# A change to a kernel

A Trainium2 kernel in Tile for eight cores. Each change is traced through the code before it is run; then its result is given, and at the end why.

## The reference

~~~python
import numpy as np
import jax
import jax.numpy as jnp
def _softmax(x, axis=-1):
    return jax.nn.softmax(x, axis=axis)
def _gelu(x):
    return jax.nn.gelu(x, approximate=True)
def _silu(x):
    return jax.nn.silu(x)
def _sigmoid(x):
    return jax.nn.sigmoid(x)
def _layernorm(x, axis=-1, eps=1e-05):
    m = jnp.mean(x, axis=axis, keepdims=True)
    v = jnp.var(x, axis=axis, keepdims=True)
    return (x - m) / jnp.sqrt(v + eps)
def _scatter_add(tgt, idx, src, axis=0):
    return tgt.at[idx].add(src)
def _segment_sum(src, seg, n):
    return jax.ops.segment_sum(src, seg, n)
kernel_name = 'mk_seq_postln_d1_jaxref_r4_0ffbc5'
def setup_float32(seed: int=0):
    np.random.seed(seed)
    _w = jnp.asarray
    def _L0_attn_setup():
        import math
        import jax, jax.numpy as jnp
        import numpy as np
        NUM_HEAD = 16
        EMB = 512
        HEAD_DIM = EMB // NUM_HEAD
        B, T = (2, 512)
        def get_slopes(n):
            start = 2 ** (-2 ** (-(math.log2(n) - 3)))
            return np.array([start * start ** i for i in range(n)], dtype=np.float32)
        key = jax.random.key(0)
        ks = jax.random.split(key, 5)
        x = jax.random.normal(ks[0], (B, T, EMB), jnp.float32)
        def w(k, scale=0.02):
            return jax.random.normal(k, (EMB, EMB), jnp.float32) * scale
        return {'x': x, 'Wq': w(ks[1]), 'bq': jnp.zeros((EMB,), jnp.float32), 'Wk': w(ks[2]), 'bk': jnp.zeros((EMB,), jnp.float32), 'Wv': w(ks[3]), 'bv': jnp.zeros((EMB,), jnp.float32), 'Wo': w(ks[4], scale=0.02 / math.sqrt(24)), 'bo': jnp.zeros((EMB,), jnp.float32)}
    _L0_attn_in = _L0_attn_setup()
    def _L0_ffn_setup():
        import jax, jax.numpy as jnp
        import numpy as np
        D_MODEL = 512
        D_FF = 2048
        N_EXPERTS = 4
        B, S = (2, 512)
        key = jax.random.key(0)
        ks = jax.random.split(key, 6)
        scale = 0.02
        return {'hidden_states': jax.random.normal(ks[0], (B, S, D_MODEL), dtype=jnp.float32), 'Wr': jax.random.normal(ks[1], (D_MODEL, N_EXPERTS), dtype=jnp.float32) * scale, 'br': jnp.zeros((N_EXPERTS,), dtype=jnp.float32), 'Wg': jax.random.normal(ks[2], (N_EXPERTS, D_MODEL, D_FF), dtype=jnp.float32) * scale, 'Wu': jax.random.normal(ks[3], (N_EXPERTS, D_MODEL, D_FF), dtype=jnp.float32) * scale, 'Wd': jax.random.normal(ks[4], (N_EXPERTS, D_FF, D_MODEL), dtype=jnp.float32) * scale}
    _L0_ffn_in = _L0_ffn_setup()
    _d = {'L0_attn_x': _L0_attn_in['x'], 'L0_attn_Wq': _L0_attn_in['Wq'], 'L0_attn_bq': _L0_attn_in['bq'], 'L0_attn_Wk': _L0_attn_in['Wk'], 'L0_attn_bk': _L0_attn_in['bk'], 'L0_attn_Wv': _L0_attn_in['Wv'], 'L0_attn_bv': _L0_attn_in['bv'], 'L0_attn_Wo': _L0_attn_in['Wo'], 'L0_attn_bo': _L0_attn_in['bo'], 'L0_ffn_Wr': _L0_ffn_in['Wr'], 'L0_ffn_br': _L0_ffn_in['br'], 'L0_ffn_Wg': _L0_ffn_in['Wg'], 'L0_ffn_Wu': _L0_ffn_in['Wu'], 'L0_ffn_Wd': _L0_ffn_in['Wd']}
    _x0 = _d['L0_attn_x']
    _d['L0_attn_x'] = jax.random.normal(jax.random.fold_in(jax.random.key(0), 1), (4, 512, 512), dtype=_x0.dtype)
    del _x0
    return _d
def reference_float32(L0_attn_x, L0_attn_Wq, L0_attn_bq, L0_attn_Wk, L0_attn_bk, L0_attn_Wv, L0_attn_bv, L0_attn_Wo, L0_attn_bo, L0_ffn_Wr, L0_ffn_br, L0_ffn_Wg, L0_ffn_Wu, L0_ffn_Wd):
    def _L0_attn_ref(x, Wq, bq, Wk, bk, Wv, bv, Wo, bo):
        import math
        import jax, jax.numpy as jnp
        import numpy as np
        NUM_HEAD = 16
        EMB = 512
        HEAD_DIM = EMB // NUM_HEAD
        B, T = (2, 512)
        def get_slopes(n):
            start = 2 ** (-2 ** (-(math.log2(n) - 3)))
            return np.array([start * start ** i for i in range(n)], dtype=np.float32)
        Bx, Tx, C = x.shape
        slopes = jnp.asarray(get_slopes(NUM_HEAD))
        def split_heads(y):
            return y.reshape(Bx, Tx, NUM_HEAD, HEAD_DIM).transpose(0, 2, 1, 3)
        q = split_heads(x @ Wq + bq)
        k = split_heads(x @ Wk + bk)
        v = split_heads(x @ Wv + bv)
        attn = jnp.einsum('bhqd,bhkd->bhqk', q, k) / jnp.sqrt(jnp.float32(HEAD_DIM))
        alibi = -slopes[:, None, None] * (Tx - 1 - jnp.arange(Tx, dtype=jnp.float32))[None, None, :]
        attn = attn + alibi
        causal = jnp.tril(jnp.ones((Tx, Tx), dtype=bool))[None, None]
        attn = jnp.where(causal, attn, jnp.finfo(jnp.float32).min)
        p = jax.nn.softmax(attn, axis=-1)
        out = jnp.einsum('bhqk,bhkd->bhqd', p, v).transpose(0, 2, 1, 3).reshape(Bx, Tx, C)
        return out @ Wo + bo
    def _L0_ffn_ref(hidden_states, Wr, br, Wg, Wu, Wd):
        import jax, jax.numpy as jnp
        import numpy as np
        D_MODEL = 512
        D_FF = 2048
        N_EXPERTS = 4
        B, S = (2, 512)
        b, s, d = hidden_states.shape
        x = hidden_states.reshape(-1, d)
        logits = x @ Wr + br
        probs = jax.nn.softmax(logits, axis=-1)
        top_w, top_idx = jax.lax.top_k(probs, 1)
        g = jnp.einsum('td,edf->tef', x, Wg)
        u = jnp.einsum('td,edf->tef', x, Wu)
        h = jax.nn.silu(g) * u
        y = jnp.einsum('tef,efd->ted', h, Wd)
        sel = jnp.take_along_axis(y, top_idx[:, :, None], axis=1)[:, 0]
        out = sel * top_w
        return out.reshape(b, s, d)
    x = L0_attn_x
    x = _layernorm(x + _L0_attn_ref(x, L0_attn_Wq, L0_attn_bq, L0_attn_Wk, L0_attn_bk, L0_attn_Wv, L0_attn_bv, L0_attn_Wo, L0_attn_bo), axis=-1)
    x = _layernorm(x + _L0_ffn_ref(x, L0_ffn_Wr, L0_ffn_br, L0_ffn_Wg, L0_ffn_Wu, L0_ffn_Wd), axis=-1)
    return x
_drawn_inputs = setup_float32
def setup_float32(seed=0):
    import zlib
    import numpy as np
    out = dict(_drawn_inputs(seed))
    spreads = {'L0_attn_bq': (0.0, 0.8),
     'L0_attn_bk': (0.0, 0.8),
     'L0_attn_bv': (0.0, 0.8),
     'L0_attn_bo': (0.0, 0.1),
     'L0_ffn_br': (0.0, 0.394)}
    factors = {'L0_attn_Wq': 8.0, 'L0_attn_Wk': 8.0, 'L0_attn_Wv': 4.601, 'L0_attn_Wo': 3.733}
    for name, (base, spread) in spreads.items():
        noise = np.random.default_rng([zlib.crc32(name.encode()), seed]).standard_normal(out[name].shape)
        drawn = base * np.exp(spread * noise) if base else spread * noise
        out[name] = jnp.asarray(drawn.astype(out[name].dtype))
    for name, factor in factors.items():
        out[name] = (out[name] * factor).astype(out[name].dtype)
    return out
def setup_inputs():
    return {k: jnp.asarray(v).astype(jnp.bfloat16) for k, v in setup_float32(0).items()}
def reference(**inputs):
    out = reference_float32(**{k: v.astype(jnp.float32) for k, v in inputs.items()})
    return jax.tree.map(lambda v: v.astype(jnp.bfloat16), out)
~~~

## The kernel

This version passes the check below.

~~~python
import math
import numpy as np
import ml_dtypes
import concourse.bass as bass
from concourse import mybir
from concourse.libnrt import (
    PhysicalAddress,
    get_dma_mask_from_physical,
    logical_to_physical_core_id,
)
from concourse.kernels.custom_comms.operand import DstId, remote_transfer
BF = mybir.dt.bfloat16
F32 = mybir.dt.float32
I32 = mybir.dt.int32
I16 = mybir.dt.int16
ALU = mybir.AluOpType
ACTF = mybir.ActivationFunctionType
AX = mybir.AxisListType
NEG = -1e30
FILL = (0, 0, 0, 0)
SLOPES = np.array([2.0 ** (-0.5 * (h + 1)) for h in range(16)], dtype=np.float32)
def input_shard_spec():
    return {
        "L0_attn_x": (("core_a", "core_b"), None, None),
        "L0_ffn_Wg": (None, None, "hbm"),
        "L0_ffn_Wu": (None, None, "hbm"),
        "L0_ffn_Wd": (None, "hbm", None),
    }
def _tile_of(c, t):
    return c if t == 0 else 3 - c
def _consts():
    base = np.zeros((2, 128, 768), np.float32)
    kaug = np.zeros((2, 128, 512), np.float32)
    p = np.arange(128)
    cm = np.zeros((2, 128, 256), np.float32)
    for c in range(2):
        order = [c, 1 - c, 3 - c, 2 + c]
        kpos = np.concatenate([t * 128 + p for t in order])
        for t, off, nk in ((0, 0, 256), (1, 256, 512)):
            q = _tile_of(c, t) * 128 + p
            k = kpos[:nk] if t == 0 else kpos.reshape(4, 128)[[0, 2, 1, 3]].reshape(-1)
            base[c, :, off : off + nk] = np.where(
                k[None, :] <= q[:, None], (k[None, :] - 256).astype(np.float32), NEG
            )
        ma = np.zeros(512)
        mb = np.zeros(512)
        if c == 0:
            ma[128:256] = NEG
        else:
            mb[384:512] = NEG
        for j in range(4):
            for r, v in enumerate((kpos - 256.0, np.ones(512), ma, mb)):
                kaug[c, 32 * j + r] = v
    tri = (p[:, None] < p[None, :]).astype(np.float32)
    e0 = np.zeros((128, 128))
    e0[0] = 1.0
    e01 = np.zeros((128, 128))
    e01[0:2] = 1.0
    offr = np.zeros((128, 8))
    offr[0] = np.tile([0.0, -512.0, 512.0, -1024.0], 2)
    offr[1] = np.tile([0.0, 1.0, 0.0, 1.0], 2)
    cst = np.concatenate([tri, np.ones((128, 128)), NEG * (p[:, None] > p[None, :]), e0, e01, offr], axis=1)
    fc = np.zeros((128, 64), np.float32)
    fc[:, 0:8] = np.tile([4.0, 3.0, 2.0, 1.0], 2)
    fc[:, 16:24] = np.tile([1.0, -1.0, 1.0, -1.0], 2)
    fc[:, 48] = -0.5
    for g in range(4):
        fc[:, 49 + g] = 1.0 / (math.sqrt(32.0) * SLOPES[4 * g + p // 32])
    fc[:, 24:32] = 128.0 * np.arange(8)[None, :] + p[:, None]
    iota = np.tile(np.arange(1024, dtype=np.int16)[None, :], (128, 1))
    b = ml_dtypes.bfloat16
    return base.astype(b), kaug.astype(b), cst.astype(b), fc, iota
def _phys(arm, r):
    return logical_to_physical_core_id(arm.logical - arm.logical % 8 + r, arm.node_id_4, trn_type="TRN2")
def _send(tcc, arm, jobs):
    transfers = []
    for r, mask, sem, src, dst in jobs:
        ph = _phys(arm, r)
        pa = PhysicalAddress.from_phys(ph)
        m = get_dma_mask_from_physical(arm.pa.phys, ph) & mask
        transfers.append(
            remote_transfer(
                dst_ids=[DstId(rid=pa.rid, pnc=pa.pnc)],
                dma_engine_mask=m,
                remote_sem=sem.sem,
                src=src,
                dst=dst,
            )
        )
    tcc.remote_dma_fused(transfers)
def kernel(tc, ins, outs):
    nc = tc.nc
    out = outs[0]
    x = ins["L0_attn_x"]
    Pool = mybir.EngineType.Pool
    ALL8 = [list(range(8))]
    d = {k.replace("L0_attn_", "").replace("L0_ffn_", ""): v for k, v in ins.items()}
    base_np, kaug_np, cst_np, fc_np, iota_np = _consts()
    base_d = nc.inline_tensor(base_np, name="c_base")
    kaug_d = nc.inline_tensor(kaug_np, name="c_kaug")
    ident_d = nc.inline_tensor(np.eye(128).astype(ml_dtypes.bfloat16), name="c_ident")
    cst_d = nc.inline_tensor(cst_np, name="c_cst")
    fc_d = nc.inline_tensor(fc_np, name="c_fc")
    iota_d = nc.inline_tensor(iota_np, name="c_iota")
    with tc.sbuf_pool(name="sb", bufs=1) as sb, tc.sbuf_pool(name="wk", bufs=2) as wk, tc.psum_pool(
        name="ps", bufs=1
    ) as ps, tc.manual_schedule(engines={mybir.EngineType.PE, mybir.EngineType.Activation, mybir.EngineType.DVE, mybir.EngineType.SP}):
        def S(shape, dt, name, tag=None):
            return sb.tile(shape, dt, name=name, tag=tag or name)
        rings = {}
        for tag, n in (("s", 2), ("t", 4), ("o", 2)):
            rings[tag] = [ps.tile([128, 512], F32, name=f"bank_{tag}{i}", tag=f"bank_{tag}{i}") for i in range(n)]
        def P(tag, dt=F32):
            bank = rings[tag].pop(0)
            rings[tag].append(bank)
            return bank if dt == F32 else bank[:].bitcast(BF)
        zt = S([128, 512], BF, "zt")
        nc.vector.memset(zt[:], 0.0)
        brow = S([128, 1032], BF, "brow")
        nc.vector.memset(brow[:], 0.0)
        def warm(n):
            for _ in range(n):
                bank = P("t")
                nc.tensor.matmul(bank[:], lhsT=zt[:, 0:128], rhs=zt[:], start=True, stop=True)
        for bank in rings["s"] + rings["o"] + rings["t"]:
            nc.tensor.matmul(bank[:], lhsT=zt[:, 0:128], rhs=zt[:], start=True, stop=True)
        ident_t = S([128, 128], BF, "ident")
        nc.scalar.dma_start(out=ident_t[:], in_=ident_d[:, :])
        ident = ident_t[:]
        wkk = S([128, 4, 512], BF, "wkk")
        nc.scalar.dma_start(out=wkk[:], in_=d["Wk"].rearrange("(k p) n -> p k n", p=128))
        wr = S([128, 4, 4], BF, "wr")
        pid_sp = nc.sync.partition_id()
        c = pid_sp % 2
        first_sp = pid_sp == 0
        xs = S([128, 2, 512], BF, "xs")
        for i, tl in enumerate((c, 3 - c)):
            nc.sync.dma_start(out=xs[:, i, :], in_=x[0, bass.ds(tl * 128, 128), :])
        bqk = S([128, 2, 4], BF, "bqk")
        nc.sync.dma_start(out=bqk[:, 1, :], in_=d["bk"].rearrange("(g p) -> p g", p=128))
        nc.sync.dma_start(out=bqk[:, 0, :], in_=d["bq"].rearrange("(g p) -> p g", p=128))
        fcs = S([128, 64], F32, "fcs")
        nc.scalar.dma_start(out=fcs[:], in_=fc_d[:, :])
        wq = S([128, 4, 512], BF, "wq")
        nc.sync.dma_start(out=wq[:], in_=d["Wq"].rearrange("(k p) n -> p k n", p=128))
        base = S([128, 768], BF, "base")
        nc.sync.dma_start(out=base[:], in_=base_d[bass.ds(c, 1), :, :].rearrange("o p n -> (o p) n"))
        wv = S([128, 4, 512], BF, "wv")
        nc.sync.dma_start(out=wv[:], in_=d["Wv"].rearrange("(k p) n -> p k n", p=128))
        cst = S([128, 648], BF, "cst")
        nc.sync.dma_start(out=cst[:], in_=cst_d[:, :])
        nc.gpsimd.dma_start(out=brow[0:1, 0:512], in_=d["bv"].rearrange("(o n) -> o n", o=1))
        qaugt = S([128, 4, 2, 128], BF, "qaugt")
        qaugm = [qaugt[:, g] for g in range(4)]
        kaug = S([128, 512], BF, "kaug")
        nc.sync.dma_start(out=kaug[:], in_=kaug_d[bass.ds(c, 1), :, :].rearrange("o p n -> (o p) n"))
        nc.gpsimd.dma_start(out=brow[0:1, 512:1024], in_=d["bo"].rearrange("(o n) -> o n", o=1))
        for i in range(2):
            nc.gpsimd.dma_start(
                out=brow[0:1, 1024 + 4 * i : 1028 + 4 * i], in_=d["br"].rearrange("(o n) -> o n", o=1)
            )
        nc.sync.dma_start(out=wr[:], in_=d["Wr"].rearrange("(k p) n -> p k n", p=128))
        KO = S([128, 4, 256], BF, "KO")
        KP = S([128, 4, 256], BF, "KP")
        XO = S([128, 2, 512], BF, "XO")
        gate = S([1, 64], BF, "gate")
        wo = S([128, 4, 512], BF, "wo")
        iota = S([128, 1024], I16, "iota")
        wg, wu, wd = [], [], []
        for e in range(4):
            wgu = S([128, 2, 4, 1024], BF, f"wgu{e}")
            wg.append(wgu[:, 0])
            wu.append(wgu[:, 1])
            wd.append(S([128, 8, 512], BF, f"wd{e}"))
        def load_gu(r, hf):
            for e in (2 * r, 2 * r + 1):
                for w, src in ((wg[e], d["Wg"]), (wu[e], d["Wu"])):
                    nc.sync.dma_start(
                        out=w[:, :, 512 * hf : 512 * hf + 512],
                        in_=src[e, :, 512 * hf : 512 * hf + 512].rearrange("(k p) n -> p k n", p=128),
                    )
        def load_d(r):
            for e in (2 * r, 2 * r + 1):
                nc.sync.dma_start(out=wd[e][:], in_=d["Wd"][e].rearrange("(f p) n -> p f n", p=128))
        def load_first():
            nc.sync.dma_start(out=gate[0:1, 0:32], in_=VP[0:1, 0, 0, 0:32])
            nc.sync.dma_start(out=wo[:], in_=d["Wo"].rearrange("(k p) n -> p k n", p=128))
            nc.sync.dma_start(out=iota[:], in_=iota_d[:, :])
            load_gu(0, 0)
            load_gu(1, 0)
            load_gu(0, 1)
        def load_second():
            nc.sync.dma_start(out=gate[0:1, 32:64], in_=XO[0:1, 0, 0:32])
            load_gu(1, 1)
            load_d(0)
            load_d(1)
        tri = cst[:, 0:128]
        ones = cst[:, 128:256]
        msk = cst[:, 256:384]
        e0 = cst[:, 384:512]
        e01 = cst[:, 512:640]
        offr = cst[:, 640:648]
        QTz = [S([128, 4, 256], BF, f"QTz{g}") for g in range(4)]
        for g in range(4):
            nc.vector.memset(QTz[g][:].rearrange("p j n -> p (j n)"), 0.0)
        nc.vector.memset(qaugt[:].rearrange("p g t n -> p (g t n)"), 0.0)
        nc.vector.memset(qaugt[:].rearrange("p g t (j n) -> p (g t j) n", n=32)[:, :, 0:1], 1.0)
        for t in range(2):
            nc.vector.memset(
                qaugt[:, :, t, :].rearrange("p g (j n) -> p g j n", n=32)[:, :, :, 2 + t : 3 + t], 1.0
            )
        bf32 = S([128, 2, 4], F32, "bf32")
        nc.vector.tensor_copy(out=bf32[:, 1, :], in_=bqk[:, 1, :])
        nc.vector.tensor_tensor(out=bf32[:, 0, :], in0=bqk[:, 0, :], in1=fcs[:, 49:53], op=ALU.mult)
        VO = S([128, 2, 16, 33], BF, "VO")
        VP = S([128, 2, 16, 33], BF, "VP")
        nc.vector.memset(VO[:, :, :, 32:33], 1.0)
        xT = S([128, 4, 256], BF, "xT")
        for half in range(2):
            pt = P("o", BF)
            for q in range(4):
                k, i = 2 * half + q // 2, q % 2
                nc.tensor.transpose(pt[:, 128 * q : 128 * q + 128], xs[:, i, 128 * k : 128 * k + 128], ident)
            dst = xT[:, 2 * half : 2 * half + 2, :].rearrange("p k n -> p (k n)")
            if half == 0:
                nc.scalar.copy(out=dst, in_=pt[:, 0:512])
            else:
                nc.vector.tensor_copy(out=dst, in_=pt[:, 0:512])
        QT = [S([128, 256], BF, f"QT{g}") for g in range(4)]
        def kblk(g, sl):
            return (KP if sl % 2 else KO)[:, g, 128 * (sl // 2) : 128 * (sl // 2) + 128]
        def vblk(sl, h):
            return (VP if sl % 2 else VO)[:, sl // 2, h, :]
        def kproj(g):
            pk = P("t")
            for k in range(4):
                nc.tensor.matmul(
                    pk[:, 0:256], lhsT=wkk[:, k, 128 * g : 128 * g + 128], rhs=xT[:, k, :], start=k == 0, stop=k == 3
                )
            if g % 2 == 0:
                nc.scalar.activation(
                    out=KO[:, g, :], in_=pk[:, 0:256], func=ACTF.Identity, bias=bf32[:, 1, g : g + 1], scale=1.0
                )
            else:
                nc.vector.tensor_scalar(
                    out=KO[:, g, :], in0=pk[:, 0:256], scalar1=bf32[:, 1, g : g + 1], scalar2=None, op0=ALU.add
                )
        def qproj(g):
            pq = P("t")
            for k in range(4):
                nc.tensor.matmul(
                    pq[:, 0:256], lhsT=wq[:, k, 128 * g : 128 * g + 128], rhs=xT[:, k, :], start=k == 0, stop=k == 3
                )
            qb = bf32[:, 0, g : g + 1]
            qs = fcs[:, 49 + g : 50 + g]
            if g == 0:
                nc.vector.tensor_scalar(
                    out=QT[g][:], in0=pq[:, 0:256], scalar1=qs, scalar2=qb, op0=ALU.mult, op1=ALU.add
                )
                for j in range(4):
                    r = slice(32 * j, 32 * j + 32)
                    if j < 2:
                        nc.scalar.activation(
                            out=QTz[g][r, j, :], in_=pq[r, 0:256], func=ACTF.Identity, bias=bf32[r, 0, g : g + 1],
                            scale=fcs[r, 49 + g : 50 + g],
                        )
                    else:
                        nc.vector.tensor_copy(out=QTz[g][r, j, :], in_=QT[g][r, :])
            else:
                nc.scalar.activation(out=QT[g][:], in_=pq[:, 0:256], func=ACTF.Identity, bias=qb, scale=qs)
                for j in range(4):
                    r = slice(32 * j, 32 * j + 32)
                    nc.gpsimd.tensor_copy(out=QTz[g][r, j, :], in_=QT[g][r, :])
        def vproj(i):
            pv = P("t")
            for k in range(4):
                nc.tensor.matmul(
                    pv[:], lhsT=xT[:, k, 128 * i : 128 * i + 128], rhs=wv[:, k, :], start=k == 0, stop=False
                )
            nc.tensor.matmul(pv[:], lhsT=e0, rhs=brow[:, 0:512], start=False, stop=True)
            nc.scalar.copy(out=VO[:, i, :, 0:32], in_=pv[:].rearrange("p (h e) -> p h e", e=32))
        def smax(g, j, t):
            n, o = ((256, 0), (512, 256))[t]
            r = slice(32 * j, 32 * j + 32)
            pa = P("s")
            q = slice(128 * t, 128 * t + 128)
            m = n // 2
            lh = QTz[g][:, j, q]
            if FILL[g] and t == 0:
                nc.tensor.matmul(
                    pa[:, 0 : FILL[g]], lhsT=zt[:, 0:128], rhs=zt[:, 0 : FILL[g]], start=True, stop=True
                )
            for n2, kk in enumerate((KO, KP)):
                rh = kk[:, g, 0:m]
                nc.tensor.matmul(pa[:, m * n2 : m * n2 + m], lhsT=lh, rhs=rh, start=n2 == 0, stop=n2 == 1)
            junk = wk.tile([128, 512], BF, name="junk", tag="junk", bufs=4)
            nc.vector.tensor_tensor_reduce(
                out=junk[:, 0:n], in0=pa[:, 0:n], in1=base[:, o : o + n], scale=-1.0,
                scalar=3e38, op0=ALU.add, op1=ALU.min, accum_out=qaugm[g][:, t, 32 * j + 1 : 32 * j + 2],
            )
        qa = [None] * 4
        def augT(g):
            pt = P("o", BF)
            for t in range(2):
                nc.tensor.transpose(pt[:, 128 * t : 128 * t + 128], qaugm[g][:, t, :], ident)
            qa[g] = S([128, 256], BF, f"qa{g}")
            if g == 3:
                nc.vector.tensor_copy(out=qa[g][:], in_=pt[:, 0:256])
            else:
                nc.scalar.copy(out=qa[g][:], in_=pt[:, 0:256])
        EX = {}
        def expo(g, u):
            banks = [P("t") for _ in range(4)]
            for b2 in range(2):
                bl = 2 * u + b2
                kb = slice(128 * bl, 128 * bl + 128)
                w = 256 if u == 0 else 128
                qs = slice(256 - w, 256)
                for src, lh in ((QT[g], kblk(g, bl)), (qa[g], kaug[:, kb])):
                    for j in range(4):
                        r = slice(32 * j, 32 * j + 32)
                        nc.tensor.matmul(
                            banks[j][:, w * b2 : w * b2 + w], lhsT=lh[r], rhs=src[r, qs],
                            start=(b2 == 0 and src is QT[g]), stop=False,
                        )
            for j in range(4):
                nc.tensor.matmul(banks[j][:, 0:128], lhsT=ident, rhs=msk, start=False, stop=True)
            for j in range(4):
                n = 512 if u == 0 else 256
                e = wk.tile([128, n], BF, name=f"e{u}", tag=f"e{u}", bufs=8)
                nc.scalar.activation(out=e[:], in_=banks[j][:, 0:n], func=ACTF.Exp, scale=float(SLOPES[4 * g + j]))
                EX[g, u, j] = e
        OT = S([128, 4, 2, 128], BF, "OT")
        ON = {}
        def pv(g, ts=(0, 1)):
            po = P("o")
            pov = po[:, 0:264].rearrange("p (t j e) -> p t j e", t=2, e=33)
            for j in range(4):
                h = 4 * g + j
                e0, e1 = EX[g, 0, j], EX[g, 1, j]
                parts = (
                    ((e0[:, 0:128], 0), (e0[:, 256:384], 1)),
                    ((e0[:, 128:256], 0), (e0[:, 384:512], 1), (e1[:, 0:128], 2), (e1[:, 128:256], 3)),
                )
                for t in ts:
                    for n, (lh, bl) in enumerate(parts[t]):
                        nc.tensor.matmul(
                            pov[:, t, j, :], lhsT=lh, rhs=vblk(bl, h), start=n == 0, stop=n == len(parts[t]) - 1
                        )
            w = slice(ts[0], ts[-1] + 1)
            n = len(ts)
            rec = wk.tile([128, 2, 4, 1], F32, name="rec", tag="rec")
            nc.vector.reciprocal(out=rec[:, w], in_=pov[:, w, :, 32:33])
            on = wk.tile([128, 2, 4, 32], BF, name="on", tag="on")
            nc.vector.tensor_tensor(
                out=on[:, w], in0=pov[:, w, :, 0:32], in1=rec[:, w].to_broadcast([128, n, 4, 32]), op=ALU.mult
            )
            ON[g] = on
        def pvB(g, ts=(0, 1)):
            on = ON[g]
            pt = P("o", BF)
            for t in ts:
                nc.tensor.transpose(
                    pt[:, 128 * t : 128 * t + 128], on[:, t].rearrange("p j e -> p (j e)"), ident
                )
            a, b = 128 * ts[0], 128 * ts[-1] + 128
            dst = OT[:, g].rearrange("p t n -> p (t n)")[:, a:b]
            if g < 2:
                nc.scalar.copy(out=dst, in_=pt[:, a:b])
            else:
                nc.vector.tensor_copy(out=dst, in_=pt[:, a:b])
        pw = {}
        def wo_part(gs, last=False, ts=(0, 1)):
            for t in ts:
                if t not in pw:
                    pw[t] = P("s")
                    nc.tensor.matmul(pw[t][:], lhsT=e0, rhs=brow[:, 512:1024], start=True, stop=False)
                    nc.tensor.matmul(pw[t][:], lhsT=ident, rhs=xs[:, t, :], start=False, stop=False)
                for g in gs:
                    nc.tensor.matmul(
                        pw[t][:], lhsT=OT[:, g, t, :], rhs=wo[:, g, :], start=False, stop=last and g == gs[-1]
                    )
        def inter(g, **others):
            for i in range(8):
                smax(g, i // 2, i % 2)
                for f in others.get(f"u{i}", ()):
                    f()
        L = lambda f, *a: (lambda: f(*a))
        s_all, t_all, o_all = list(rings["s"]), list(rings["t"]), list(rings["o"])
        rings["s"] = s_all + [o_all[1]]
        rings["o"] = [o_all[0]]
        t5 = []
        with tc.collective(
            replica_groups=ALL8, shared_outs=[KP[:], VP[:]], sems=3, alternate_barrier_sems=True
        ) as cc:
            for h2 in range(2):
                kproj(2 * h2)
                kproj(2 * h2 + 1)
                hs = slice(2 * h2, 2 * h2 + 2)
                for arm in tc.SwitchCoreId([Pool], n=512):
                    rank = arm.logical % 8
                    _send(cc, arm, [(rank ^ 1, 0xFFFF, cc.sems[h2], KO[:, hs], KP[:, hs])])
            cc.wait_inc(cc.sems[0], 16, acquire=[KP[:, 0:2]])
            cc.wait_inc(cc.sems[1], 16, acquire=[KP[:, 2:4]])
            qproj(0)
            def send_v():
                for arm in tc.SwitchCoreId([Pool], n=512):
                    rank = arm.logical % 8
                    _send(cc, arm, [(rank ^ 1, 0xFFFF, cc.sems[2], VO[:], VP[:])])
                cc.wait_inc(cc.sems[2], 16, acquire=[VP[:]])
            inter(0, u1=[L(qproj, 1)], u3=[L(vproj, 0)], u5=[L(qproj, 2)])
            inter(
                1, u0=[L(vproj, 1), send_v], u2=[L(augT, 0), lambda: rings["t"].extend(t5)],
                u3=[L(expo, 0, 0)], u5=[L(qproj, 3)],
            )
        load_first()
        for g in (2, 3):
            inter(
                g, u1=[L(expo, g - 2, 1)], u2=[L(augT, g - 1)], u4=[L(expo, g - 1, 0)], u5=[L(pv, g - 2)],
                u7=[L(pvB, g - 2)],
            )
        expo(2, 1)
        rings["s"], rings["t"], rings["o"] = s_all, t_all, o_all
        augT(3)
        pv(2)
        expo(3, 0)
        pvB(2)
        wo_part([0, 1])
        expo(3, 1)
        pv(3, (0,))
        wo_part([2])
        pvB(3, (0,))
        pv(3, (1,))
        warm(1)
        wo_part([3], True, (0,))
        def lst(r):
            st = wk.tile([128, 6], F32, name="st", tag="st")
            nc.vector.bn_stats(out=st[:], in_=r)
            return st
        def lrs(st):
            mv = wk.tile([128, 2], F32, name="mv", tag="mv")
            rs = wk.tile([128, 2], F32, name="rs", tag="rs")
            nc.vector.bn_aggr(out=mv[:], in_=st[:])
            nc.vector.tensor_scalar(out=rs[:, 1:2], in0=mv[:, 1:2], scalar1=1e-5, scalar2=None, op0=ALU.add)
            nc.gpsimd.tensor_tensor(out=rs[:, 0:1], in0=rs[:, 1:2], in1=fcs[:, 48:49], op=ALU.pow)
            return mv, rs
        def lapply(dst, r, mv, rs):
            nc.vector.tensor_scalar(
                out=dst, in0=r, scalar1=mv[:, 0:1], scalar2=rs[:, 0:1], op0=ALU.subtract, op1=ALU.mult
            )
        def lapply_act(dst, r, mv, rs):
            nb = wk.tile([128, 1], F32, name="nb", tag="nb")
            nc.vector.scalar_tensor_tensor(
                out=nb[:], in0=mv[:, 0:1], scalar=-1.0, in1=rs[:, 0:1], op0=ALU.mult, op1=ALU.mult
            )
            nc.scalar.activation(out=dst, in_=r, func=ACTF.Identity, bias=nb[:], scale=rs[:, 0:1])
        first_act = nc.scalar.partition_id() == 0
        x1 = S([128, 2, 512], BF, "x1")
        stA = lst(pw[0][:])
        pvB(3, (1,))
        warm(1)
        mrA = lrs(stA)
        wo_part([3], True, (1,))
        stB = lst(pw[1][:])
        warm(5)
        mx = S([128, 4, 1], F32, "mx")
        nmx = S([128, 2, 1], F32, "nmx")
        sc = S([128, 4, 4], F32, "sc")
        sm = S([128, 4, 1], F32, "sm")
        oh = S([128, 4, 4], F32, "oh")
        ohs = S([128, 4, 4], BF, "ohs")
        pj = S([128, 4, 4], F32, "pj")
        ps_ = S([128, 4, 1], F32, "ps_")
        ex = S([128, 2, 4], F32, "ex")
        tw = S([128, 2, 1], F32, "tw")
        cnt = S([1, 4], I32, "cnt")
        Pm = [S([128, 4, 512], BF, f"Pm{r}") for r in range(2)]
        XT = S([128, 4, 4, 128], BF, "XT", "wq")
        XPs = [x1[:, 0, :], x1[:, 1, :], XO[:, 0, :], XO[:, 1, :]]
        pl = P("o")
        pr = P("o")
        def ra(i, act):
            pt = P("t", BF)
            for k in range(4):
                nc.tensor.transpose(pt[:, 128 * k : 128 * k + 128], XPs[i][:, 128 * k : 128 * k + 128], ident)
            dst = XT[:, i].rearrange("p k n -> p (k n)")
            if act:
                nc.scalar.copy(out=dst, in_=pt[:, 0:512])
            else:
                nc.vector.tensor_copy(out=dst, in_=pt[:, 0:512])
        def rl(i):
            o = pl[:, 4 * i : 4 * i + 4]
            nc.tensor.matmul(o, lhsT=e0, rhs=brow[:, 1024:1028], start=True, stop=False)
            for k in range(4):
                nc.tensor.matmul(o, lhsT=XT[:, i, k, :], rhs=wr[:, k, :], start=False, stop=k == 3)
        def rb(*ii):
            plv = pl[:, 0:16].rearrange("p (i e) -> p i e", e=4)
            w = slice(ii[0], ii[-1] + 1)
            n = len(ii)
            nc.vector.tensor_reduce(out=mx[:, w], in_=plv[:, w], axis=AX.X, op=ALU.max)
            for i in ii:
                nc.vector.scalar_tensor_tensor(
                    out=sc[:, i, :], in0=plv[:, i, :], scalar=mx[:, i], in1=fcs[:, 0:4], op0=ALU.is_equal, op1=ALU.mult
                )
            nc.vector.tensor_reduce(out=sm[:, w], in_=sc[:, w], axis=AX.X, op=ALU.max)
            nc.vector.tensor_tensor(
                out=ohs[:, w], in0=sc[:, w], in1=sm[:, w].to_broadcast([128, n, 4]), op=ALU.is_equal
            )
            for i in ii:
                nc.vector.scalar_tensor_tensor(
                    out=oh[:, i, :], in0=sc[:, i, :], scalar=sm[:, i], in1=fcs[:, 16:20], op0=ALU.is_equal, op1=ALU.mult
                )
            for i in ii:
                if i < 2:
                    nc.vector.tensor_scalar(out=nmx[:, i], in0=mx[:, i], scalar1=-1.0, scalar2=None, op0=ALU.mult)
        def rc(i):
            o = pr[:, 4 * i : 4 * i + 4]
            nc.tensor.matmul(o, lhsT=e01, rhs=offr[:, 0:4], start=True, stop=False)
            for i2 in range(i):
                nc.tensor.matmul(o, lhsT=ones, rhs=ohs[:, i2, :], start=False, stop=False)
            nc.tensor.matmul(o, lhsT=tri, rhs=ohs[:, i, :], start=False, stop=True)
        def rd(i):
            nc.vector.tensor_tensor_reduce(
                out=pj[:, i, :], in0=pr[:, 4 * i : 4 * i + 4], in1=oh[:, i, :], scale=1.0, scalar=0.0,
                op0=ALU.mult, op1=ALU.add, accum_out=ps_[:, i],
            )
        def rp(i, r):
            nc.vector.tensor_scalar(
                out=Pm[r][:, i, :], in0=iota[:, 512 * r : 512 * r + 512], scalar1=ps_[:, i], scalar2=None,
                op0=ALU.is_equal,
            )
        with tc.collective(replica_groups=ALL8, shared_outs=[XO[:]], sems=2, alternate_barrier_sems=True) as cc:
            def send_x1(t):
                for arm in tc.SwitchCoreId([Pool], n=512):
                    rank = arm.logical % 8
                    _send(cc, arm, [(rank ^ 1, 0xFFFF, cc.sems[t], x1[:, t], XO[:, t])])
            lapply_act(x1[:, 0, :], pw[0][:], *mrA)
            send_x1(0)
            mrB = lrs(stB)
            lapply(x1[:, 1, :], pw[1][:], *mrB)
            send_x1(1)
            for t in range(2):
                cc.wait_inc(cc.sems[t], 16, acquire=[XO[:, t]])
        ra(0, True)
        ra(1, True)
        warm(1)
        rl(0)
        rl(1)
        rb(0, 1)
        warm(2)
        ra(2, True)
        rc(0)
        rc(1)
        rd(0)
        rd(1)
        rl(2)
        rp(0, 0)
        warm(1)
        rb(2)
        ra(3, True)
        for i in range(2):
            nc.scalar.activation(
                out=ex[:, i, :], in_=pl[:, 4 * i : 4 * i + 4], func=ACTF.Exp, bias=nmx[:, i], accum_out=tw[:, i]
            )
        dum = S([128, 1], F32, "dum")
        nc.scalar.activation(out=dum[:], in_=fcs[:, 48:49], func=ACTF.Silu)
        load_second()
        warm(1)
        rc(2)
        rl(3)
        rp(1, 0)
        rd(2)
        rb(3)
        warm(3)
        pc = P("t")
        for i in range(4):
            nc.tensor.matmul(pc[:, 0:4], lhsT=ones, rhs=ohs[:, i, :], start=i == 0, stop=i == 3)
        rc(3)
        rp(2, 0)
        nc.vector.tensor_scalar(out=cnt[:], in0=pc[0:1, 0:4], scalar1=1.0, scalar2=None, op0=ALU.max)
        rd(3)
        rp(3, 0)
        psh = S([128, 4, 1], BF, "psh")
        psl = S([128, 4, 1], BF, "psl")
        nc.vector.tensor_copy(out=psh[:], in_=ps_[:])
        nc.vector.tensor_tensor(out=psl[:], in0=ps_[:], in1=psh[:], op=ALU.subtract)
        for i in range(4):
            rp(i, 1)
        nc.vector.reciprocal(out=tw[:], in_=tw[:])
        warm(3)
        srs = {}
        def load_counts(*es):
            ns = [
                nc.values_load(
                    cnt[0:1, e : e + 1], engines=(mybir.EngineType.PE,), min_val=1, max_val=512,
                    skip_runtime_bounds_check_because="a count of at most 512 tokens, clamped to at least 1",
                )
                for e in es
            ]
            for e in es:
                srs[e] = nc.tensor.shape_register(e)
            nc.tensor.move_shape(
                [srs[e] for e in es], [[(1 if e % 2 == 0 else -1, n)] for e, n in zip(es, ns)]
            )
        def view(ap, e):
            v = ap[:, 0:512] if e % 2 == 0 else ap[:, 511::-1]
            return v.shape_from_register(srs[e])
        PTt = [S([128, 2, 512], BF, f"PT{b}", f"QTz{b}") for b in range(4)]
        PT = [PTt[b // 2][:, b % 2, :] for b in range(8)]
        Xs = [[S([128, 512], BF, f"Xs{r}{k}", None) for k in range(4)] for r in range(2)]
        Y = [[None] * 4, [None] * 4]
        YS = [None, None]
        H = [[None] * 8, [None] * 8]
        def permute(r):
            for k in range(4):
                px = P("s" if k < 2 else "o")
                for e in (2 * r, 2 * r + 1):
                    for i in range(4):
                        nc.tensor.matmul(
                            view(px, e),
                            lhsT=XPs[i][:, 128 * k : 128 * k + 128],
                            rhs=view(Pm[r][:, i, :], e),
                            start=i == 0,
                            stop=i == 3,
                        )
                if k % 2 == 0:
                    nc.scalar.copy(out=Xs[r][k][:], in_=px[:])
                else:
                    nc.vector.tensor_copy(out=Xs[r][k][:], in_=px[:])
        posr = S([128, 512], I16, "posr")
        def pos_rows():
            pz = P("o")
            for i in range(4):
                for n, part in enumerate((psh, psl)):
                    nc.tensor.matmul(
                        pz[:, 128 * i : 128 * i + 128], lhsT=part[:, i].to_broadcast([128, 128]), rhs=ident,
                        start=n == 0, stop=n == 1,
                    )
            nc.vector.tensor_copy(out=posr[:], in_=pz[:])
        def ptrans(r, b):
            n = 4 * r + b
            nc.vector.tensor_scalar(
                out=PT[n], in0=posr[:], scalar1=fcs[:, 24 + n : 25 + n], scalar2=None, op0=ALU.is_equal
            )
        def gu(r, f):
            pg = P("s")
            pu = P("t")
            for e in (2 * r, 2 * r + 1):
                for pp, w in ((pg, wg[e]), (pu, wu[e])):
                    for k in range(4):
                        nc.tensor.matmul(
                            view(pp, e), lhsT=w[:, k, 128 * f : 128 * f + 128], rhs=view(Xs[r][k], e),
                            start=k == 0, stop=k == 3,
                        )
            sg = wk.tile([128, 512], BF, name="sg", tag="sg")
            nc.scalar.activation(out=sg[:], in_=pg[:], func=ACTF.Silu)
            H[r][f] = wk.tile([128, 512], BF, name="H", tag=f"e{1 - r}", bufs=8)
            nc.vector.tensor_tensor(out=H[r][f][:], in0=pu[:], in1=sg[:], op=ALU.mult)
        Yt = [
            [S([128, 2, 512], BF, f"Y{r}{h2}", f"Y0{h2}" if r == 0 else ("KO", "KP")[h2]) for h2 in range(2)]
            for r in range(2)
        ]
        def down(r, qs=range(4)):
            for q in qs:
                py = P("o")
                for e in (2 * r, 2 * r + 1):
                    for f in range(8):
                        nc.tensor.matmul(
                            view(py, e), lhsT=wd[e][:, f, 128 * q : 128 * q + 128], rhs=view(H[r][f], e),
                            start=f == 0, stop=f == 7,
                        )
                Y[r][q] = Yt[r][q // 2][:, q % 2, :]
                if q % 2 == 0:
                    nc.scalar.copy(out=Y[r][q], in_=py[:])
                else:
                    nc.vector.tensor_copy(out=Y[r][q], in_=py[:])
        def ytrans(r):
            YS[r] = S([128, 4, 512], BF, f"YS{r}", f"Pm{r}")
            for b in range(4):
                pt = P("s" if b < 2 else "o", BF)
                for q in range(4):
                    nc.tensor.transpose(
                        pt[:, 128 * q : 128 * q + 128], Y[r][q][:, 128 * b : 128 * b + 128], ident
                    )
                if b % 2 == 0:
                    nc.scalar.copy(out=YS[r][:, b, :], in_=pt[:, 0:512])
                else:
                    nc.vector.tensor_copy(out=YS[r][:, b, :], in_=pt[:, 0:512])
        load_counts(0, 1)
        permute(0)
        load_counts(2, 3)
        permute(1)
        pos_rows()
        for f2 in range(0, 8, 2):
            for r in range(2):
                for f in (f2, f2 + 1):
                    gu(r, f)
                    ptrans(r, f // 2) if f % 2 else None
        Z = S([128, 2, 4, 2, 512], BF, "Z", "wgu0")
        nc.gpsimd.memset(Z[:].rearrange("p a b i n -> p (a b i n)").bitcast(F32), 0.0)
        down(0)
        down(1, (0,))
        ytrans(0)
        down(1, (1, 2, 3))
        up = {}
        def unperm_a(i):
            up[i] = P("t")
            for b in range(4):
                nc.tensor.matmul(
                    up[i][:], lhsT=PT[b][:, 128 * i : 128 * i + 128], rhs=YS[0][:, b, :], start=b == 0, stop=False
                )
        unperm_a(2)
        unperm_a(0)
        ytrans(1)
        unperm_a(3)
        ysend = S([128, 2, 512], BF, "ysend", "xs")
        R = S([128, 2, 512], BF, "R", "wv")
        u0 = S([128, 2, 512], F32, "u0", "wkk")
        fin = S([128, 2, 512], BF, "fin")
        def unperm(i):
            for b in range(4):
                nc.tensor.matmul(
                    up[i][:], lhsT=PT[4 + b][:, 128 * i : 128 * i + 128], rhs=YS[1][:, b, :],
                    start=False, stop=b == 3,
                )
            if i >= 2:
                nc.scalar.copy(out=ysend[:, i - 2, :], in_=up[i][:])
        def own(i):
            nc.vector.scalar_tensor_tensor(
                out=u0[:, i, :], in0=up[i][:], scalar=tw[:, i], in1=x1[:, i, :], op0=ALU.mult, op1=ALU.add
            )
        with tc.collective(replica_groups=ALL8, shared_outs=[R[:]], sems=2, alternate_barrier_sems=True) as cc:
            for t in range(2):
                unperm(2 + t)
                for arm in tc.SwitchCoreId([Pool], n=512):
                    rank = arm.logical % 8
                    _send(cc, arm, [(rank ^ 1, 0xFFFF, cc.sems[t], ysend[:, t], R[:, t])])
                if t == 0:
                    unperm(0)
                    own(0)
            unperm_a(1)
            unperm(1)
            for t in range(2):
                cc.wait_inc(cc.sems[t], 16, acquire=[R[:, t]])
        with tc.collective(replica_groups=ALL8, shared_outs=[Z[:]], sems=4, alternate_barrier_sems=True) as cc:
            rt = [wk.tile([128, 512], F32, name=f"r{t}", tag=f"r{t}", bufs=1) for t in range(2)]
            def resid(t):
                nc.vector.scalar_tensor_tensor(
                    out=rt[t][:], in0=R[:, t, :], scalar=tw[:, t], in1=u0[:, t, :], op0=ALU.mult, op1=ALU.add
                )
            def send_z(t):
                for arm in tc.SwitchCoreId([Pool], n=512):
                    rank = arm.logical % 8
                    b, c_ = rank // 2, rank % 2
                    dst = Z[:, t, b, c_ if t == 0 else 1 - c_, :]
                    _send(cc, arm, [(0, 0xFFFF, cc.sems[2 * t + b // 2], fin[:, t], dst)])
            def wait_z(t):
                for arm in tc.SwitchCoreId([Pool], n=512):
                    if arm.logical % 8 == 0:
                        for bb in range(2):
                            cc.wait_inc(
                                cc.sems[2 * t + bb], 64 if bb == 0 else 32, acquire=[Z[:, t, 2 * bb : 2 * bb + 2]]
                            )
            def outs_z(t):
                for b in range(4):
                    eng, first = ((nc.sync, first_sp), (nc.scalar, first_act))[b % 2]
                    eng.dma_start(
                        out=out[b, 256 * t : 256 * t + 256, :].rearrange("(i p) n -> p i n", p=128),
                        in_=Z[:, t, b],
                        cond=first,
                    )
            resid(0)
            m0 = lrs(lst(rt[0][:]))
            own(1)
            lapply(fin[:, 0, :], rt[0][:], *m0)
            send_z(0)
            resid(1)
            m1 = lrs(lst(rt[1][:]))
            lapply(fin[:, 1, :], rt[1][:], *m1)
            wait_z(0)
            outs_z(0)
            send_z(1)
            wait_z(1)
        outs_z(1)
~~~

## The check

Each version is built for the chip and then run in the instruction-level simulator with its race detector on. The run must end, and the outputs must be finite and agree with the reference within bounds. A version can fail by a data race, a semaphore race, a deadlock, NaN or inf, wrong values, a read of memory that it has not written, or a refusal by the build. The simulator fills memory that was never written with NaN and refuses most reads of bytes that still belong to an earlier tile. Tile gives a tile its slot at its first write; tiles of one tag take their slots in the order in which the code first writes them, while other ready work may be reordered; a deadlock over slots is found when the kernel is built.

## Change 1, to the kernel above

~~~diff
--- before.py
+++ after.py
@@ -309,20 +309,22 @@
             else:
                 nc.scalar.copy(out=qa[g][:], in_=pt[:, 0:256])
         EX = {}
-        def expo(g, u):
-            banks = [P("t") for _ in range(4)]
+        def expo_qk(g, u, banks, which):
+            w = 256 if u == 0 else 128
+            qs = slice(256 - w, 256)
             for b2 in range(2):
                 bl = 2 * u + b2
                 kb = slice(128 * bl, 128 * bl + 128)
-                w = 256 if u == 0 else 128
-                qs = slice(256 - w, 256)
-                for src, lh in ((QT[g], kblk(g, bl)), (qa[g], kaug[:, kb])):
+                pairs = {"q": (QT[g], kblk(g, bl)), "a": (qa[g], kaug[:, kb])}
+                for n in which:
+                    src, lh = pairs[n]
                     for j in range(4):
                         r = slice(32 * j, 32 * j + 32)
                         nc.tensor.matmul(
                             banks[j][:, w * b2 : w * b2 + w], lhsT=lh[r], rhs=src[r, qs],
-                            start=(b2 == 0 and src is QT[g]), stop=False,
+                            start=(b2 == 0 and n == "q"), stop=False,
                         )
+        def expo_end(g, u, banks):
             for j in range(4):
                 nc.tensor.matmul(banks[j][:, 0:128], lhsT=ident, rhs=msk, start=False, stop=True)
             for j in range(4):
@@ -330,10 +332,14 @@
                 e = wk.tile([128, n], BF, name=f"e{u}", tag=f"e{u}", bufs=8)
                 nc.scalar.activation(out=e[:], in_=banks[j][:, 0:n], func=ACTF.Exp, scale=float(SLOPES[4 * g + j]))
                 EX[g, u, j] = e
+        def expo(g, u, banks=None):
+            banks = banks or [P("t") for _ in range(4)]
+            expo_qk(g, u, banks, "qa")
+            expo_end(g, u, banks)
         OT = S([128, 4, 2, 128], BF, "OT")
         ON = {}
-        def pv(g, ts=(0, 1)):
-            po = P("o")
+        def pv(g, ts=(0, 1), po=None):
+            po = po or P("o")
             pov = po[:, 0:264].rearrange("p (t j e) -> p t j e", t=2, e=33)
             for j in range(4):
                 h = 4 * g + j
@@ -356,9 +362,9 @@
                 out=on[:, w], in0=pov[:, w, :, 0:32], in1=rec[:, w].to_broadcast([128, n, 4, 32]), op=ALU.mult
             )
             ON[g] = on
-        def pvB(g, ts=(0, 1)):
+        def pvB(g, ts=(0, 1), pt=None):
             on = ON[g]
-            pt = P("o", BF)
+            pt = P("o", BF) if pt is None else pt[:].bitcast(BF)
             for t in ts:
                 nc.tensor.transpose(
                     pt[:, 128 * t : 128 * t + 128], on[:, t].rearrange("p j e -> p (j e)"), ident
@@ -369,17 +375,6 @@
                 nc.scalar.copy(out=dst, in_=pt[:, a:b])
             else:
                 nc.vector.tensor_copy(out=dst, in_=pt[:, a:b])
-        pw = {}
-        def wo_part(gs, last=False, ts=(0, 1)):
-            for t in ts:
-                if t not in pw:
-                    pw[t] = P("s")
-                    nc.tensor.matmul(pw[t][:], lhsT=e0, rhs=brow[:, 512:1024], start=True, stop=False)
-                    nc.tensor.matmul(pw[t][:], lhsT=ident, rhs=xs[:, t, :], start=False, stop=False)
-                for g in gs:
-                    nc.tensor.matmul(
-                        pw[t][:], lhsT=OT[:, g, t, :], rhs=wo[:, g, :], start=False, stop=last and g == gs[-1]
-                    )
         def inter(g, **others):
             for i in range(8):
                 smax(g, i // 2, i % 2)
@@ -420,19 +415,39 @@
                 u7=[L(pvB, g - 2)],
             )
         expo(2, 1)
+        augT(3)
         rings["s"], rings["t"], rings["o"] = s_all, t_all, o_all
-        augT(3)
-        pv(2)
-        expo(3, 0)
-        pvB(2)
-        wo_part([0, 1])
-        expo(3, 1)
-        pv(3, (0,))
-        wo_part([2])
-        pvB(3, (0,))
-        pv(3, (1,))
-        warm(1)
-        wo_part([3], True, (0,))
+        s0, s1 = s_all
+        o0, o1 = o_all
+        t0, t1, t2, t3 = t_all
+        b30 = [s0, s1, o1, t0]
+        expo_qk(3, 0, b30, "q")
+        expo_qk(3, 0, b30, "a")
+        expo_end(3, 0, b30)
+        expo(3, 1, [t1, t2, t3, o0])
+        pv(2, po=s0)
+        pw = {0: s1, 1: o1}
+        def wo_start(t):
+            nc.tensor.matmul(pw[t][:], lhsT=e0, rhs=brow[:, 512:1024], start=True, stop=False)
+            nc.tensor.matmul(pw[t][:], lhsT=ident, rhs=xs[:, t, :], start=False, stop=False)
+        def wo_mm(t, *gs):
+            for g in gs:
+                nc.tensor.matmul(pw[t][:], lhsT=OT[:, g, t, :], rhs=wo[:, g, :], start=False, stop=g == 3)
+        wo_start(0)
+        wo_mm(0, 0)
+        wo_start(1)
+        pvB(2, pt=t0)
+        pv(3, (0,), po=s0)
+        wo_mm(0, 1)
+        wo_mm(1, 0)
+        pv(3, (1,), po=t1)
+        pvB(3, (0,), pt=t2)
+        wo_mm(0, 2)
+        wo_mm(1, 1)
+        wo_mm(0, 3)
+        pvB(3, (1,), pt=t3)
+        wo_mm(1, 2)
+        wo_mm(1, 3)
         def lst(r):
             st = wk.tile([128, 6], F32, name="st", tag="st")
             nc.vector.bn_stats(out=st[:], in_=r)
@@ -457,10 +472,7 @@
         first_act = nc.scalar.partition_id() == 0
         x1 = S([128, 2, 512], BF, "x1")
         stA = lst(pw[0][:])
-        pvB(3, (1,))
-        warm(1)
         mrA = lrs(stA)
-        wo_part([3], True, (1,))
         stB = lst(pw[1][:])
         warm(5)
         mx = S([128, 4, 1], F32, "mx")
@@ -558,16 +570,16 @@
         warm(1)
         rb(2)
         ra(3, True)
-        for i in range(2):
-            nc.scalar.activation(
-                out=ex[:, i, :], in_=pl[:, 4 * i : 4 * i + 4], func=ACTF.Exp, bias=nmx[:, i], accum_out=tw[:, i]
-            )
-        dum = S([128, 1], F32, "dum")
-        nc.scalar.activation(out=dum[:], in_=fcs[:, 48:49], func=ACTF.Silu)
         load_second()
         warm(1)
         rc(2)
         rl(3)
+        for i in range(2):
+            nc.scalar.activation(
+                out=ex[:, i, :], in_=pl[:, 4 * i : 4 * i + 4], func=ACTF.Exp, bias=nmx[:, i], accum_out=tw[:, i]
+            )
+        dum = S([128, 1], F32, "dum")
+        nc.scalar.activation(out=dum[:], in_=fcs[:, 48:49], func=ACTF.Silu)
         rp(1, 0)
         rd(2)
         rb(3)
@@ -698,10 +710,10 @@
                     ptrans(r, f // 2) if f % 2 else None
         Z = S([128, 2, 4, 2, 512], BF, "Z", "wgu0")
         nc.gpsimd.memset(Z[:].rearrange("p a b i n -> p (a b i n)").bitcast(F32), 0.0)
-        down(0)
-        down(1, (0,))
+        for r, q in ((0, 0), (1, 0), (0, 1), (0, 2), (1, 1), (0, 3), (1, 2)):
+            down(r, (q,))
         ytrans(0)
-        down(1, (1, 2, 3))
+        down(1, (3,))
         up = {}
         def unperm_a(i):
             up[i] = P("t")
~~~

### Trace

**Step 1. The hunks in order.**
- `expo` is split into `expo_qk` (score and bias matmuls selected by "q"/"a"), `expo_end` (mask, Exp, `EX`), and a wrapper taking `banks`.
- `pv` gains `po=None` and `pvB` gains `pt=None`, naming explicit PSUM banks.
- `wo_part` is removed. `wo_start` and `wo_mm` replace it, with `pw = {0: s1, 1: o1}`.
- - The tail of attention is re-ordered: `augT(3)` comes before the ring restore, group 3 scores go to s0, s1, o1, t0 and then t1, t2, t3, o0, and the `pv`/`pvB` calls over s0, t0, t1, t2, t3 are interleaved with the `wo_mm` calls into s1 and o1. Pool tags `rec` and `on` (bufs=2) are touched.
- `pvB(3, (1,))`, one `warm(1)` and the last `wo_part` leave the layernorm section.
- The two router Exp activations on `pl` and the Silu `dum` move after `rl(3)`.
- `down` calls are interleaved over r and q, with `ytrans(0)` before `down(1, (3,))`.

**Step 2. Accumulation bits in split `expo_qk`.** For `expo_qk(3, 0, b30, "q")`, w=256. Trip b2=0 writes columns 0:256 of each bank with start=True, which clears the bits of the whole 2 KiB bank over all four quadrants. Trip b2=1 writes columns 256:512 with start=False where bits are clear, so it overwrites. The "a" call then has n == "a", start=False on both trips, and adds. The mask adds on 0:128. In the wrapper, "qa" iterates q, a for each b2, which is the old order. The Trainium skill's page on PSUM states this clear-then-overwrite behaviour, and each bank j holds only one group. The sums are unchanged.

**Step 3. Which banks are live?** `s_all`, `t_all`, `o_all` were copied before any rotation mattered (the two `P("o", BF)` calls for xT returned the o ring to its order). In `b30`, s0, s1 and o1 last held smax scores read by `tensor_tensor_reduce`; t0 last held group 2 scores read by Exp. o0 held the transposes of `augT(3)`, copied to `qa[3]` before `expo(3, 1, ...)` writes it. These are tile accesses in program order, so Tile puts waits between them. Later, s0 is free after the Exp of (3,0,j=0), t0 after j=3, t1..t3 after (3,1,0..2), and s1 and o1 after j=1 and j=2 of (3,0). No bank is overwritten ahead of its reader in the code's order.

**Step 4. Slots of `e0`/`e1`.** Each tag has 8 slots and each group takes 4. Group 3 needs the slots of group 1, whose last reader is `pv(1)` in `inter(3)` at u5, earlier on PE. No cycle forms.

**Step 5. Who feeds `pvB` now?** `pv` ends with `ON[g] = on`, a single entry per group. `on` is a fresh `[128, 2, 4, 32]` tile each call, and only `out=on[:, w]` is written, with `w = slice(ts[0], ts[-1] + 1)`.
- `pv(2, po=s0)`: w = 0:2, `ON[2]` = tile A, both halves written.
- `pvB(2, pt=t0)`: reads A halves 0 and 1.
- `pv(3, (0,), po=s0)`: w = 0:1, `ON[3]` = tile B, only half 0 written.
- `pv(3, (1,), po=t1)`: w = 1:2, `ON[3]` = tile C, only half 1 written.
- `pvB(3, (0,), pt=t2)`: `on = ON[3]` is now C, and it transposes `on[:, 0]`.

Is half 0 of C written anywhere? The only writer is `out=on[:, w]` with w = 1:2. It is not. In the earlier version `pvB(3, (0,))` stood before `pv(3, (1,))`, so it found B; the new order loses B, whose half 0 is never read.

**Step 6. What lies in C's half 0?** The tag `on` has 2 slots; calls in order are pv0, pv1, pv2, pv3(0), pv3(1). C therefore reuses a slot of this tag, most naturally A's, released once `pvB(2)` has read it. Each half is 4·32·2 = 256 bytes per partition. C's half 0 still has the bytes of an earlier `on` tile, which C has not overwritten. The simulator refuses such a read. This transpose is unconditional on PE on every core.

**Step 7. Remaining `ON` use.** `pvB(3, (1,), pt=t3)` reads C half 1, which is written. `rec` is used inside `pv` alone.

**Step 8. Output projection.** `wo_start(0)` opens s1 and `wo_start(1)` opens o1, each with one start=True over 512 columns; no other start falls in those banks before `wo_mm(t, 3)` sets stop. `OT[:, 2]` is written by `pvB(2)` before `wo_mm(0, 2)`. `OT[:, 3, 0]` comes from the faulty `pvB(3, (0,))` before `wo_mm(0, 3)`.

**Step 9. Does `pr` collide with `pw[1]`?** Rings restart at o0, o1, so `pl` = o0 and `pr` = o1 = `pw[1]`. The first write of `pr` is `rc(0)`, after `lapply(x1[:, 1, :], pw[1][:], *mrB)` in program order, and it is the same tile, so the dependency is tracked.

**Step 10. Moved Exp.** `rl(2)` and `rl(3)` write columns 8:16 of `pl`. Their start=True clears bits and not data, so columns 0:8 read by Exp keep their logits. `tw` is written before `reciprocal(out=tw[:])`.

**Step 11. Interleaved `down`.** The calls give Y[0] for q=0..3 before `ytrans(0)`, and Y[1] q=3 before `ytrans(1)`. KO and KP have had their last score reads, so the Y1 tiles can take those slots. Each `py` is copied out and the o ring alternates.

**Step 12. Forecast.** One certain fault stands: `pvB(3, (0,), pt=t2)` reads `ON[3][:, 0]` of a tile in which only half 1 was written, on every schedule. It would give wrong attention for group 3 if let through, but the refusal of bytes that still belong to an earlier tile is met first, before any output exists. The expected failure is a read of unwritten tile data.

Verdict before the run: it reads memory that it has not written, or goes out of bounds (chance of passing: 2 in 100).

### Result

The version gave wrong values.

~~~text
AssertionError: relative error 2.832324e-01 > 2e-2
assert 0.2832323739810567 < 0.02
~~~

## Trying a fix

Step 5 found it: `pvB(3, (0,), pt=t2)` takes the half-0 operand from the tile of `pv(3, (1,), po=t1)`. No refusal came; the wrong group 3 values reach the output as relative error 0.2832 against 0.02. Each half needs its own `ON` entry.

~~~diff
--- before.py
+++ after.py
@@ -362,11 +362,11 @@
                 out=on[:, w], in0=pov[:, w, :, 0:32], in1=rec[:, w].to_broadcast([128, n, 4, 32]), op=ALU.mult
             )
-            ON[g] = on
+            for t in ts:
+                ON[g, t] = on
         def pvB(g, ts=(0, 1), pt=None):
-            on = ON[g]
             pt = P("o", BF) if pt is None else pt[:].bitcast(BF)
             for t in ts:
                 nc.tensor.transpose(
-                    pt[:, 128 * t : 128 * t + 128], on[:, t].rearrange("p j e -> p (j e)"), ident
+                    pt[:, 128 * t : 128 * t + 128], ON[g, t][:, t].rearrange("p j e -> p (j e)"), ident
                 )
             a, b = 128 * ts[0], 128 * ts[-1] + 128
~~~

Each transpose now reads the tile whose matching half was written, and the new order stays. The two half tiles of group 3 are alive together, which fills the two slots of tag `on`; the older tile in the second slot has its last read in `pvB(2, pt=t0)`, earlier on PE, so no deadlock over slots follows. The PSUM banks, the moved Exp and the interleaved `down` calls recount cleanly; a fault hidden there is the remaining risk. Chance of passing: 90 in 100.

The patched version passed the check.

The pass confirms that the per-half key in `ON` cures the fault; on a chip the patched version was not run. It adds no order and gives up no part of the change. Putting `pvB(3, (0,), pt=t2)` back before `pv(3, (1,), po=t1)` would also mend it, at the price of that piece of the new order. The other hunks were run only together, so none is proven alone.

## Why change 1 failed

A Python dictionary key keeps only its last value; the rule comes from the code. The earlier kernel had `ON[g] = on` too, and only its call order protected it, since each half of group 3 was transposed before the next `pv` replaced the entry. A chip would be harmed, since its transpose also reads the wrong bytes (not run).

The trace in hindsight. Step 5 found the real fault, so the place was right. Step 6 went wrong at "The simulator refuses such a read", and step 12 ranked that refusal as "met first", so its expected failure, "a read of unwritten tile data", was also wrong. The check's text does say that most reads of bytes still belonging to an earlier tile are refused, but the run ended in a comparison of values.

What was assumed is that this read of the unwritten half of a reused slot is among the reads that the simulator refuses. The result shows that this read was not stopped; which reads of such bytes the simulator lets through is not printed.

Steps 5 and 6 had already traced what the bytes were: most likely those of the tile of `pv(2, po=s0)`, with both halves written. That made them finite and plausible, which points to wrong values if the refusal does not fire. Step 12 named that outcome and set it aside.

The patched version passed with nothing else altered, so no second fault showed.

To carry over. When calls that pass a tile through a Python dictionary are re-ordered, list each key's writes and reads in the new order. If a reader gets a partly written tile in a reused slot, weigh finite stale data as an outcome besides a refusal.
